# A change to a kernel

A Trainium2 kernel in Tile for eight cores. Each change is traced through the code before it is run; then its result is given, and at the end why.

## The inputs

From the reference program:

~~~python
kernel_name = 'mk_conv_seq_d2_conv_nchw1024_r2_ce673d'
~~~

The reference program's inputs, by name, type and shape, before any split over the cores:

~~~text
x: bfloat16 [32, 512, 14, 14]
L0_conv_w1: bfloat16 [128, 512, 1, 1]
L0_conv_b1: bfloat16 [128]
L0_conv_g1: bfloat16 [128]
L0_conv_be1: bfloat16 [128]
L0_conv_w2: bfloat16 [128, 128, 3, 3]
L0_conv_b2: bfloat16 [128]
L0_conv_g2: bfloat16 [128]
L0_conv_be2: bfloat16 [128]
L0_conv_w3: bfloat16 [512, 128, 1, 1]
L0_conv_b3: bfloat16 [512]
L0_conv_g3: bfloat16 [512]
L0_conv_be3: bfloat16 [512]
L0_conv_residual_scale: bfloat16 [1]
L1_conv_w1: bfloat16 [128, 512, 1, 1]
L1_conv_w2: bfloat16 [128, 128, 3, 3]
L1_conv_w3: bfloat16 [512, 128, 1, 1]
L1_conv_bias1b: bfloat16 [1]
L1_conv_bias2a: bfloat16 [1]
L1_conv_bias2b: bfloat16 [1]
L1_conv_bias3a: bfloat16 [1]
L1_conv_bias3b: bfloat16 [1]
L1_conv_rscale: bfloat16 [1]
L1_conv_rbias: bfloat16 [1]
~~~

## The kernel

This version passes the check below.

~~~python
from contextlib import ExitStack
import numpy as np
import concourse.bass as bass
import concourse.tile as tile
from concourse import mybir
from concourse.libnrt import (
    PhysicalAddress,
    get_dma_mask_from_physical,
    logical_to_physical_core_id,
)
BF = mybir.dt.bfloat16
F32 = mybir.dt.float32
ACTF = mybir.ActivationFunctionType
ALU = mybir.AluOpType
AX = mybir.AxisListType
ET = mybir.EngineType
N_CORES = 8
IMGS = 4
HW = 196
NJ = 4
NPIX = 32 * HW
EPS = 1e-5
def input_shard_spec():
    return {"x": (("core_a", "core_b", "hbm"), None, None, None)}
def kernel(tc, ins, outs):
    nc = tc.nc
    out = outs[0]
    x = ins["x"]
    GROUPS = [list(range(N_CORES))]
    const = np.zeros((128, 136), np.float32)
    const[:, :128] = np.eye(128)
    for r in range(16):
        if r % 2 == 0:
            const[r, 128] = 1.0 / NPIX
            const[r, 129] = -1.0 / NPIX
        else:
            const[r, 130] = 1.0 / NPIX
    const[16, 130] = 1.0
    for r in range(32):
        const[r, 131] = 1.0 / NPIX
        const[r, 132 + r % 4] = 1.0 / NPIX
    const[32, 132:136] = 1.0
    const_dram = nc.inline_tensor(const)
    with ExitStack() as ctx:
        sb = ctx.enter_context(tc.sbuf_pool(name="sb", bufs=1))
        ps = ctx.enter_context(tc.psum_pool(name="ps", bufs=1))
        def bank(i, name, shape=(128, 512), dt=F32):
            return ps.tile(list(shape), dt, tag=f"b{i}", bufs=1, name=name)
        xs = [sb.tile([128, NJ, HW], BF, name=f"x{n}") for n in range(IMGS)]
        w1n = [sb.tile([128, 512], BF, name=f"w1n{l}") for l in range(2)]
        w2n = [sb.tile([128, 1152], BF, name=f"w2n{l}") for l in range(2)]
        w3n = [sb.tile([128, 512], BF, name=f"w3n{l}") for l in range(2)]
        cst = sb.tile([128, 136], F32, name="cst")
        identb = sb.tile([128, 128], BF, name="identb")
        gb = sb.tile([128, 12], BF, name="gb")
        gf = sb.tile([128, 12], F32, name="gf")
        scal = sb.tile([1, 8], BF, name="scal")
        ones = sb.tile([1, 128], BF, name="ones")
        junk = sb.tile([128, 512], BF, name="junk")
        junkv = sb.tile([128, 512], BF, name="junkv")
        recv = [sb.tile([17, 128], F32, name=f"recv{k}") for k in range(2)]
        recvm = sb.tile([32, 128], F32, name="recvm")
        recvq = sb.tile([33, 128], F32, name="recvq")
        slots = sb.tile([128, 28, NJ * HW], BF, name="slots")
        def col(name):
            return ins[name].rearrange("(p o) -> p o", o=1)
        def load_x(eng, n):
            eng.dma_start(
                out=xs[n][:].rearrange("p j f -> p (j f)"),
                in_=x[n].rearrange("(p j) h w -> p (j h w)", p=128),
            )
        def load_w(eng, l, which):
            if which == 3:
                eng.dma_start(
                    out=w3n[l][:],
                    in_=ins[f"L{l}_conv_w3"].rearrange("(p j) i h w -> p (j i h w)", j=NJ),
                )
            else:
                t = (w1n if which == 1 else w2n)[l]
                eng.dma_start(
                    out=t[:], in_=ins[f"L{l}_conv_w{which}"].rearrange("o i h w -> o (i h w)")
                )
        for t in recv:
            nc.vector.memset(t[:], EPS)
        nc.vector.memset(recvq[:], EPS)
        nc.gpsimd.memset(identb[:], 1.0)
        nc.gpsimd.affine_select(
            out=identb[:], in_=identb[:], compare_op=ALU.is_equal, fill=0.0, base=0,
            pattern=[[-1, 128]], channel_multiplier=1,
        )
        load_w(nc.sync, 0, 1)
        load_x(nc.scalar, 0)
        load_x(nc.sync, 1)
        load_x(nc.scalar, 2)
        load_x(nc.sync, 3)
        nc.gpsimd.dma_start(out=cst[:], in_=const_dram[:, :])
        load_w(nc.sync, 0, 2)
        load_w(nc.sync, 0, 3)
        for c, nm in enumerate(["L0_conv_g1", "L0_conv_be1", "L0_conv_g2", "L0_conv_be2"]):
            nc.sync.dma_start(out=gb[:, c : c + 1], in_=col(nm))
        for c, nm in enumerate(["L0_conv_g3", "L0_conv_be3"]):
            nc.sync.dma_start(
                out=gb[:, 4 + 4 * c : 8 + 4 * c], in_=ins[nm].rearrange("(p j) -> p j", j=NJ)
            )
        SC = [
            "L0_conv_residual_scale",
            "L1_conv_bias1b",
            "L1_conv_bias2a",
            "L1_conv_bias2b",
            "L1_conv_bias3a",
            "L1_conv_bias3b",
            "L1_conv_rscale",
            "L1_conv_rbias",
        ]
        for c, nm in enumerate(SC):
            nc.sync.dma_start(out=scal[:, c : c + 1], in_=col(nm))
        a1p = [sb.tile([128, 16, 16], BF, name=f"a1p{n}") for n in range(IMGS)]
        c1p = [sb.tile([128, 16, 16], BF, name=f"c1p{n}") for n in range(IMGS)]
        w1t = [sb.tile([128, NJ, 128], BF, name=f"w1t{l}") for l in range(2)]
        w2t = [sb.tile([128, 9, 128], BF, name=f"w2t{l}") for l in range(2)]
        w3t = [sb.tile([128, NJ, 128], BF, name=f"w3t{l}") for l in range(2)]
        sc = sb.tile([128, 8], F32, name="sc")
        sp = sb.tile([128, 2], F32, name="sp")
        g3 = sb.tile([128, 8], F32, name="g3")
        lb = sb.tile([128, 4], F32, name="lb")
        qa = sb.tile([128, 4], F32, name="qa")
        qb = sb.tile([128, 4], F32, name="qb")
        tiny = sb.tile([128, 2], F32, name="tiny")
        w1v = [w1n[l][:].rearrange("o (p j) -> o j p", j=NJ) for l in range(2)]
        w2v = [w2n[l][:].rearrange("o (i t) -> o t i", t=9) for l in range(2)]
        w3v = [w3n[l][:].rearrange("p (j i) -> p j i", j=NJ) for l in range(2)]
        with tc.collective(
            replica_groups=GROUPS,
            shared_outs=[
                recv[0][0:16, :], recv[1][0:16, :], recvm[:], recvq[0:32, :], slots[:],
            ],
            sems=4 + IMGS,
        ) as cc, tc.manual_schedule(engines={ET.PE, ET.Activation, ET.DVE}):
            nc.vector.memset(junk[:], 0.0)
            nc.vector.memset(ones[:], 1.0)
            nc.vector.memset(qb[:], 0.0)
            nc.vector.memset(tiny[:], 1.0)
            for t in a1p + c1p:
                nc.gpsimd.memset(t[:], 0.0)
            nc.scalar.activation(tiny[:, 1:2], tiny[:, 0:1], ACTF.Exp)
            def warm(p, k):
                for _ in range(k):
                    nc.tensor.matmul(
                        p[:, :], lhsT=junk[:, :128], rhs=junk[:], start=True, stop=True
                    )
            def transp(b, views, dst, engs):
                pt = bank(b, f"tr{nc.next_id()}", (128, 8, 128), BF)
                for i, v in enumerate(views):
                    nc.tensor.transpose(pt[:, i, :], v, identb[:])
                nb = len(views)
                if engs == "v":
                    nc.vector.tensor_copy(dst, pt[:, :nb, :])
                else:
                    nc.scalar.copy(dst, pt[:, :nb, :])
            def exchange(k, rows_ps, rsb, dst, np_):
                nc.vector.tensor_copy(rsb[:], rows_ps)
                inc = cc.remote_dma_broadcast_einops(
                    dst, rsb[:], remote_sem=cc.sems[k], repeat="R p c -> S (R p) c"
                )
                return inc
            def bn_params(k, inc, gcol, bcol, red):
                cc.wait_inc(cc.sems[k], inc, acquire=[recv[k][0:16, :]])
                nc.tensor.matmul(
                    red[:, 0:3], lhsT=recv[k][:], rhs=cst[0:17, 128:131], start=True, stop=True
                )
                pr = sb.tile([128, 8], F32, name=f"pr{k}")
                v, nmg, r, s, b, l = (pr[:, i : i + 1] for i in range(6))
                nc.vector.tensor_scalar(
                    out=v, in0=red[:, 0:1], scalar1=red[:, 1:2], scalar2=red[:, 2:3],
                    op0=ALU.mult, op1=ALU.add,
                )
                nc.vector.tensor_tensor(out=nmg, in0=red[:, 1:2], in1=gcol, op=ALU.mult)
                nc.scalar.activation(l, v, ACTF.Ln)
                nc.scalar.activation(r, l, ACTF.Exp, scale=-0.5)
                nc.vector.tensor_tensor(out=s, in0=r, in1=gcol, op=ALU.mult)
                nc.vector.tensor_scalar(
                    out=b, in0=r, scalar1=nmg, scalar2=bcol, op0=ALU.mult, op1=ALU.add
                )
                return s, b
            def sq_sum(p, st, n):
                nc.vector.reduce_sum(out=st[:, 0, n : n + 1], in_=p[:, :HW], axis=AX.X)
                nc.scalar.activation(
                    junkv[:, :HW], p[:, :HW], ACTF.Square, accum_out=st[:, 1, n : n + 1]
                )
            def rows_of(rows, st):
                for n in range(IMGS):
                    nc.tensor.matmul(
                        rows[0:2, :128], lhsT=st[:, :, n], rhs=cst[:, :128],
                        start=n == 0, stop=n == IMGS - 1,
                    )
            y1 = [bank(n, f"y1_{n}") for n in range(IMGS)]
            warm(y1[3], 4)
            transp(6, [w1v[0][:, j, :] for j in (0, 1)], w1t[0][:, 0:2, :], "v")
            transp(5, [w1v[0][:, j, :] for j in (2, 3)], w1t[0][:, 2:4, :], "a")
            st1 = sb.tile([128, 2, IMGS], F32, name="st1")
            rows1 = bank(7, "rows1")
            for n in range(IMGS):
                for j in range(NJ):
                    nc.tensor.matmul(
                        y1[n][:, :HW], lhsT=w1t[0][:, j, :], rhs=xs[n][:, j, :],
                        start=j == 0, stop=j == NJ - 1,
                    )
                if n < IMGS - 1:
                    warm(y1[3], 1)
                sq_sum(y1[n], st1, n)
            tr = bank(6, "trw2a", (128, 8, 128), BF)
            tr2 = bank(5, "trw2b", (128, 8, 128), BF)
            for t in range(5):
                nc.tensor.transpose(tr[:, t, :], w2v[0][:, t, :], identb[:])
            rows_of(rows1, st1)
            rsb1 = sb.tile([2, 128], F32, name="rsb1")
            inc = exchange(0, rows1[0:2, :128], rsb1, recv[0][0:16, :], 2)
            for t in range(5, 9):
                nc.tensor.transpose(tr2[:, t - 5, :], w2v[0][:, t, :], identb[:])
            nc.scalar.copy(w2t[0][:, 0:5, :], tr[:, 0:5, :])
            nc.vector.tensor_copy(w2t[0][:, 5:9, :], tr2[:, 0:4, :])
            tr3 = bank(4, "trw3", (128, 8, 128), BF)
            for j in range(NJ):
                nc.tensor.transpose(tr3[:, j, :], w3v[0][:, j, :], identb[:])
            nc.vector.tensor_copy(gf[:], gb[:])
            nc.scalar.copy(w3t[0][:], tr3[:, 0:4, :])
            wb = bank(6, "warm1")
            warm(wb, 5)
            red1 = bank(7, "red1")
            s1, b1 = bn_params(0, inc, gf[:, 0:1], gf[:, 1:2], red1)
            for w in (1, 2, 3):
                t = {1: w1n, 2: w2n, 3: w3n}[w][1]
                nc.gpsimd.tensor_copy(t[0:1, 0:1], b1[0:1, :])
                load_w(nc.sync, 1, w)
            def norm_relu(eng, dst, src, s, b, tmp, accum=None):
                if eng == "a":
                    nc.scalar.activation(dst, src, ACTF.Relu, bias=b, scale=s, accum_out=accum)
                else:
                    nc.vector.tensor_scalar(
                        out=tmp, in0=src, scalar1=s, scalar2=b, op0=ALU.mult, op1=ALU.add
                    )
            def img(ap):
                return ap.rearrange("p (h w) -> p h w", h=14)
            for n in range(IMGS):
                src = y1[n][:, :HW]
                if n % 2 == 0:
                    nc.scalar.activation(
                        a1p[n][:, 1:15, 1:15], img(src), ACTF.Relu, bias=b1, scale=s1
                    )
                else:
                    tmp = sb.tile([128, HW], F32, name=f"t1_{n}")
                    nc.vector.tensor_scalar(
                        out=tmp[:], in0=src, scalar1=s1, scalar2=b1, op0=ALU.mult, op1=ALU.add
                    )
                    nc.vector.tensor_scalar(
                        out=a1p[n][:, 1:15, 1:15], in0=img(tmp[:]), scalar1=0.0, scalar2=None,
                        op0=ALU.max,
                    )
            st2 = sb.tile([128, 2, IMGS], F32, name="st2")
            y2 = [bank(b, f"y2_{n}") for n, b in enumerate((4, 5, 0, 1))]
            rows2 = bank(7, "rows2")
            for n in range(IMGS):
                for t in range(9):
                    dy, dx = divmod(t, 3)
                    nc.tensor.matmul(
                        y2[n][:, :HW], lhsT=w2t[0][:, t, :],
                        rhs=a1p[n][:, dy : dy + 14, dx : dx + 14],
                        start=t == 0, stop=t == 8,
                    )
                sq_sum(y2[n], st2, n)
                if n == 1:
                    scp = bank(6, "scp", (128, 8))
                    nc.tensor.matmul(scp[:], lhsT=ones[:], rhs=scal[:], start=True, stop=True)
                    nc.vector.tensor_copy(sc[:], scp[:])
            tr = bank(6, "trw1", (128, 8, 128), BF)
            for j in range(NJ):
                nc.tensor.transpose(tr[:, j, :], w1v[1][:, j, :], identb[:])
            rows_of(rows2, st2)
            rsb2 = sb.tile([2, 128], F32, name="rsb2")
            inc = exchange(1, rows2[0:2, :128], rsb2, recv[1][0:16, :], 2)
            nc.vector.tensor_copy(w1t[1][:], tr[:, 0:4, :])
            tr = bank(2, "trw2c", (128, 8, 128), BF)
            tr2 = bank(3, "trw2d", (128, 8, 128), BF)
            for t in range(5):
                nc.tensor.transpose(tr[:, t, :], w2v[1][:, t, :], identb[:])
            for t in range(5, 9):
                nc.tensor.transpose(tr2[:, t - 5, :], w2v[1][:, t, :], identb[:])
            nc.scalar.activation(sp[:, 0:1], sc[:, 0:1], ACTF.Abs)
            nc.scalar.activation(sp[:, 0:1], sp[:, 0:1], ACTF.Exp, scale=-1.0)
            nc.scalar.activation(sp[:, 0:1], sp[:, 0:1], ACTF.Ln, bias=1.0)
            nc.scalar.copy(w2t[1][:, 0:5, :], tr[:, 0:5, :])
            nc.vector.tensor_copy(w2t[1][:, 5:9, :], tr2[:, 0:4, :])
            nc.vector.tensor_scalar(
                out=sp[:, 1:2], in0=sc[:, 0:1], scalar1=0.0, scalar2=sp[:, 0:1],
                op0=ALU.max, op1=ALU.add,
            )
            nc.vector.tensor_scalar(
                out=g3[:], in0=gf[:, 4:12], scalar1=sp[:, 1:2], scalar2=None, op0=ALU.mult
            )
            wb = bank(6, "warm2")
            warm(wb, 5)
            red2 = bank(7, "red2")
            s2, b2 = bn_params(1, inc, gf[:, 2:3], gf[:, 3:4], red2)
            xb = [sb.tile([128, 2, HW], F32, name=f"xb{n}") for n in range(IMGS)]
            for n in range(IMGS):
                for j in range(2):
                    nc.gpsimd.tensor_scalar(
                        out=xb[n][:, j, :], in0=xs[n][:, j, :], scalar1=g3[:, 4 + j : 5 + j],
                        scalar2=None, op0=ALU.add,
                    )
            a2 = sb.tile([128, IMGS, HW], BF, name="a2")
            asum = sb.tile([128, IMGS], F32, name="asum")
            zer = sb.tile([128, HW], BF, name="zer")
            nc.gpsimd.memset(zer[:], 0.0)
            def act2(n, eng):
                src = y2[n][:, :HW]
                if eng == "a":
                    nc.scalar.activation(
                        a2[:, n, :], src, ACTF.Relu, bias=b2, scale=s2,
                        accum_out=asum[:, n : n + 1],
                    )
                else:
                    tmp = sb.tile([128, HW], F32, name=f"t2_{n}")
                    nc.vector.tensor_scalar(
                        out=tmp[:], in0=src, scalar1=s2, scalar2=b2, op0=ALU.mult, op1=ALU.add
                    )
                    nc.vector.scalar_tensor_tensor(
                        out=a2[:, n, :], in0=tmp[:], scalar=0.0, in1=zer[:], op0=ALU.max,
                        op1=ALU.add, accum_out=asum[:, n : n + 1],
                    )
            act2(2, "a")
            act2(3, "v")
            act2(0, "a")
            act2(1, "v")
            y3b = {(1, 0): 2, (1, 1): 3, (1, 2): 6, (1, 3): 0, (0, 0): 1, (0, 1): 4, (0, 2): 5, (0, 3): 0}
            bn = sb.tile([128, 2, 4, 3], F32, name="bn")
            rowm = bank(7, "rowm")
            rsm = sb.tile([4, 128], F32, name="rsm")
            for c in (1, 0):
                for j in (0, 2, 1, 3):
                    p = bank(y3b[c, j], f"y3_{c}_{j}")
                    nc.tensor.matmul(
                        p[:, : 2 * HW], lhsT=w3t[0][:, j, :], rhs=a2[:, 2 * c : 2 * c + 2, :],
                        start=True, stop=True,
                    )
                    if j < 2:
                        nc.vector.bn_stats(out=bn[:, j, 2 * c : 2 * c + 2, :], in_=p[:, : 2 * HW])
                    else:
                        dst = qa if c == 1 else qb
                        nc.scalar.activation(
                            junkv[:, : 2 * HW], p[:, : 2 * HW], ACTF.Square,
                            accum_out=dst[:, j : j + 1],
                        )
                if c == 1:
                    nc.tensor.matmul(
                        rowm[0:4, :128], lhsT=asum[:], rhs=cst[:, :128], start=True, stop=True
                    )
                    incm = exchange(2, rowm[0:4, :128], rsm, recvm[:], 4)
            nc.vector.scalar_tensor_tensor(
                out=bn[:, :, :, 0], in0=bn[:, :, :, 1], scalar=float(HW), in1=bn[:, :, :, 1],
                op0=ALU.mult, op1=ALU.mult,
            )
            nc.vector.tensor_reduce(
                out=qa[:, 0:2], in_=bn[:, :, :, 0::2], axis=AX.XY, op=ALU.add
            )
            rowq = bank(7, "rowq")
            nc.tensor.matmul(rowq[0:4, :128], lhsT=qa[:], rhs=cst[:, :128], start=True, stop=False)
            nc.tensor.matmul(rowq[0:4, :128], lhsT=qb[:], rhs=cst[:, :128], start=False, stop=True)
            rsq = sb.tile([4, 128], F32, name="rsq")
            incq = exchange(3, rowq[0:4, :128], rsq, recvq[0:32, :], 4)
            cc.wait_inc(cc.sems[2], incm, acquire=[recvm[:]])
            ma = bank(2, "ma")
            nc.tensor.matmul(ma[:, 0:1], lhsT=recvm[:], rhs=cst[0:32, 131:132], start=True, stop=True)
            mf = sb.tile([128, 4], F32, name="mf")
            mh = sb.tile([128, 3], BF, name="mh")
            nc.vector.tensor_copy(mf[:, 0:1], ma[:, 0:1])
            nc.vector.tensor_copy(mh[:, 0:1], mf[:, 0:1])
            a2c = sb.tile([128, IMGS, HW], BF, name="a2c")
            nc.vector.tensor_scalar(
                out=a2c[:, 0, :], in0=a2[:, 0, :], scalar1=mf[:, 0:1], scalar2=None, op0=ALU.subtract
            )
            nc.vector.tensor_tensor(out=mf[:, 1:2], in0=mf[:, 0:1], in1=mh[:, 0:1], op=ALU.subtract)
            nc.vector.tensor_copy(mh[:, 1:2], mf[:, 1:2])
            nc.vector.tensor_tensor(out=mf[:, 2:3], in0=mf[:, 1:2], in1=mh[:, 1:2], op=ALU.subtract)
            nc.vector.tensor_copy(mh[:, 2:3], mf[:, 2:3])
            SET = [(0, 3, 6, 7), (1, 4, 5, 2)]
            y3c = {}
            def Y(n):
                for h in range(2):
                    p = bank(SET[n % 2][h], f"y3c_{n}_{h}")
                    y3c[n, h] = p
                    for jj in range(2):
                        nc.tensor.matmul(
                            p[:, jj * HW : (jj + 1) * HW], lhsT=w3t[0][:, 2 * h + jj, :],
                            rhs=a2c[:, n, :], start=True, stop=True,
                        )
            Y(0)
            m3p = bank(2, "m3p")
            for j in range(NJ):
                nc.tensor.matmul(
                    m3p[:, 3 * j : 3 * j + 3], lhsT=w3t[0][:, j, :], rhs=mh[:], start=True, stop=True
                )
            nm3 = sb.tile([128, NJ], F32, name="nm3")
            msq = sb.tile([128, NJ], F32, name="msq")
            nc.vector.tensor_reduce(
                out=nm3[:], in_=m3p[:, 0:12].rearrange("p (j k) -> p j k", k=3), axis=AX.X, op=ALU.add
            )
            nc.vector.tensor_tensor(out=msq[:], in0=nm3[:], in1=nm3[:], op=ALU.mult)
            nc.vector.tensor_scalar(
                out=a2c[:, 1:4, :], in0=a2[:, 1:4, :], scalar1=mf[:, 0:1], scalar2=None,
                op0=ALU.subtract,
            )
            tr = bank(5, "trw3b", (128, 8, 128), BF)
            for j in range(NJ):
                nc.tensor.transpose(tr[:, j, :], w3v[1][:, j, :], identb[:])
            nc.scalar.copy(w3t[1][:], tr[:, 0:4, :])
            nc.gpsimd.tensor_tensor(out=lb[:, 0:1], in0=sc[:, 1:2], in1=sc[:, 2:3], op=ALU.add)
            nc.gpsimd.tensor_tensor(out=lb[:, 1:2], in0=sc[:, 3:4], in1=sc[:, 4:5], op=ALU.add)
            nc.gpsimd.tensor_tensor(out=lb[:, 2:3], in0=sc[:, 5:6], in1=sc[:, 6:7], op=ALU.mult)
            nc.gpsimd.tensor_tensor(out=lb[:, 2:3], in0=lb[:, 2:3], in1=sc[:, 7:8], op=ALU.add)
            wb = bank(4, "warm3")
            warm(wb, 4)
            cc.wait_inc(cc.sems[3], incq, acquire=[recvq[0:32, :]])
            red3 = bank(7, "red3")
            nc.tensor.matmul(
                red3[:, 0:4], lhsT=recvq[:], rhs=cst[0:33, 132:136], start=True, stop=True
            )
            v3 = sb.tile([128, NJ], F32, name="v3")
            l3 = sb.tile([128, NJ], F32, name="l3")
            r3 = sb.tile([128, NJ], F32, name="r3")
            s3 = sb.tile([128, NJ], F32, name="s3")
            nc.vector.tensor_tensor(out=v3[:], in0=red3[:, 0:4], in1=msq[:], op=ALU.subtract)
            nc.scalar.activation(l3[:], v3[:], ACTF.Ln)
            nc.scalar.activation(r3[:], l3[:], ACTF.Exp, scale=-0.5)
            nc.vector.tensor_tensor(out=s3[:], in0=r3[:], in1=g3[:, 0:4], op=ALU.mult)
            x1 = [sb.tile([128, NJ, HW], BF, name=f"x1_{n}") for n in range(IMGS)]
            c2 = [sb.tile([128, HW], BF, name=f"c2_{n}") for n in range(IMGS)]
            os_ = [sb.tile([128, NJ, HW], BF, name=f"o{n}") for n in range(IMGS)]
            c1b, c2b, c3b = {}, {}, {}
            def X(n):
                t01 = sb.tile([128, 2, HW], F32, tag="t01", bufs=2, name=f"t01_{n}")
                t23 = sb.tile([128, 2, HW], BF, tag="t23", bufs=2, name=f"t23_{n}")
                u23 = sb.tile([128, 2, HW], BF, tag="u23", bufs=2, name=f"u23_{n}")
                for jj in range(2):
                    v = slice(jj * HW, (jj + 1) * HW)
                    nc.vector.scalar_tensor_tensor(
                        out=t01[:, jj, :], in0=y3c[n, 0][:, v], scalar=s3[:, jj : jj + 1],
                        in1=xb[n][:, jj, :], op0=ALU.mult, op1=ALU.add,
                    )
                    nc.scalar.activation(
                        t23[:, jj, :], y3c[n, 1][:, v], ACTF.Identity,
                        bias=g3[:, 6 + jj : 7 + jj], scale=s3[:, 2 + jj : 3 + jj],
                    )
                nc.scalar.activation(x1[n][:, 0:2, :], t01[:], ACTF.Relu)
                nc.vector.tensor_tensor(out=u23[:], in0=t23[:], in1=xs[n][:, 2:4, :], op=ALU.add)
                nc.vector.tensor_scalar(
                    out=x1[n][:, 2:4, :], in0=u23[:], scalar1=0.0, scalar2=None, op0=ALU.max
                )
            def C1(n):
                p = bank(SET[n % 2][0], f"c1_{n}")
                c1b[n] = p
                for j in range(NJ):
                    nc.tensor.matmul(
                        p[:, :HW], lhsT=w1t[1][:, j, :], rhs=x1[n][:, j, :],
                        start=j == 0, stop=j == NJ - 1,
                    )
            def EV1(n):
                nc.scalar.activation(
                    c1p[n][:, 1:15, 1:15], img(c1b[n][:, :HW]), ACTF.Identity, bias=lb[:, 0:1]
                )
            def ID(n):
                for h in range(2):
                    p = bank(SET[n % 2][2 + h], f"c3_{n}_{h}")
                    c3b[n, h] = p
                    nc.tensor.matmul(
                        p[:, : 2 * HW], lhsT=identb[:], rhs=x1[n][:, 2 * h : 2 * h + 2, :],
                        start=True, stop=False,
                    )
            def C2(n):
                p = bank(SET[n % 2][1], f"c2b_{n}")
                c2b[n] = p
                for t in range(9):
                    dy, dx = divmod(t, 3)
                    nc.tensor.matmul(
                        p[:, :HW], lhsT=w2t[1][:, t, :], rhs=c1p[n][:, dy : dy + 14, dx : dx + 14],
                        start=t == 0, stop=t == 8,
                    )
            def EV2(n):
                nc.vector.tensor_scalar(
                    out=c2[n][:], in0=c2b[n][:, :HW], scalar1=lb[:, 1:2], scalar2=sc[:, 6:7],
                    op0=ALU.add, op1=ALU.mult,
                )
            def C3(n):
                for h in range(2):
                    for jj in range(2):
                        nc.tensor.matmul(
                            c3b[n, h][:, jj * HW : (jj + 1) * HW], lhsT=w3t[1][:, 2 * h + jj, :],
                            rhs=c2[n][:], start=False, stop=jj == 1,
                        )
            def OUT(n):
                nc.scalar.activation(
                    os_[n][:, 0:2, :], c3b[n, 0][:, : 2 * HW].rearrange("p (j f) -> p j f", j=2),
                    ACTF.Relu, bias=lb[:, 2:3],
                )
                nc.vector.tensor_scalar(
                    out=os_[n][:, 2:4, :],
                    in0=c3b[n, 1][:, : 2 * HW].rearrange("p (j f) -> p j f", j=2),
                    scalar1=lb[:, 2:3], scalar2=0.0, op0=ALU.add, op1=ALU.max,
                )
            X(0); C1(0); Y(1); ID(0); EV1(0); X(1); C2(0); C1(1); ID(1); EV2(0); C3(0); OUT(0)
            EV1(1); Y(2); C2(1); X(2); EV2(1); C1(2); ID(2); C3(1); OUT(1)
            EV1(2); Y(3); C2(2); X(3); EV2(2); C1(3); ID(3); C3(2); OUT(2)
            EV1(3); C2(3); EV2(3); C3(3); OUT(3)
            def rank_pa(arm, r):
                base = arm.logical - arm.logical % N_CORES
                phys = logical_to_physical_core_id(base + r, arm.node_id_4, trn_type="TRN2")
                return phys, PhysicalAddress.from_phys(phys, node_id=arm.node_id_4)
            for arm in tc.SwitchCoreId([ET.Pool]):
                me = arm.logical % N_CORES
                p0, pa0 = rank_pa(arm, 0)
                if me == 0:
                    tot = sum(
                        get_dma_mask_from_physical(rank_pa(arm, r)[0], p0).bit_count()
                        for r in range(1, N_CORES)
                    )
                    for n in range(IMGS):
                        cc.wait_inc(
                            cc.sems[4 + n], tot, acquire=[slots[:, 7 * n : 7 * n + 7, :]]
                        )
                else:
                    mask = get_dma_mask_from_physical(arm.pa.phys, p0)
                    for n in range(IMGS):
                        cc.remote_dma(
                            slots[:, 7 * n + me - 1, :],
                            os_[n][:].rearrange("p j f -> p (j f)"),
                            remote_sem=cc.sems[4 + n],
                            pid=pa0.pnc,
                            routing_id=pa0.rid,
                            dma_engine_mask=mask,
                        )
            pid = nc.sync.partition_id()
            with tc.If(pid == 0):
                for n in range(IMGS):
                    nc.sync.dma_start(
                        out=out[n].rearrange("(p j) h w -> p (j h w)", p=128),
                        in_=os_[n][:].rearrange("p j f -> p (j f)"),
                    )
                for n in range(IMGS):
                    for r in range(1, N_CORES):
                        nc.sync.dma_start(
                            out=out[4 * r + n].rearrange("(p j) h w -> p (j h w)", p=128),
                            in_=slots[:, 7 * n + r - 1, :],
                        )
~~~

## The check

Each version is built for the chip and then run in the instruction-level simulator with its race detector on. The run must end, and the outputs must be finite and agree with the reference within bounds. A version can fail by a data race, a semaphore race, a deadlock, NaN or inf, wrong values, a read of memory that it has not written, or a refusal by the build. The simulator fills memory that was never written with NaN and refuses most reads of bytes that still belong to an earlier tile. Tile gives a tile its slot at its first write; tiles of one tag take their slots in the order in which the code first writes them, while other ready work may be reordered; a deadlock over slots is found when the kernel is built.

## Change 1, to the kernel above

~~~diff
--- before.py
+++ after.py
@@ -47,15 +47,17 @@
         def bank(i, name, shape=(128, 512), dt=F32):
             return ps.tile(list(shape), dt, tag=f"b{i}", bufs=1, name=name)
         xs = [sb.tile([128, NJ, HW], BF, name=f"x{n}") for n in range(IMGS)]
-        w1n = [sb.tile([128, 512], BF, name=f"w1n{l}") for l in range(2)]
-        w2n = [sb.tile([128, 1152], BF, name=f"w2n{l}") for l in range(2)]
-        w3n = [sb.tile([128, 512], BF, name=f"w3n{l}") for l in range(2)]
+        wl1 = sb.tile([128, 2176], BF, name="wl1")
+        w1n = [sb.tile([128, 512], BF, name="w1n0")[:], wl1[:, 0:512]]
+        w2n = [sb.tile([128, 1152], BF, name="w2n0")[:], wl1[:, 512:1664]]
+        w3n = [sb.tile([128, 512], BF, name="w3n0")[:], wl1[:, 1664:2176]]
         cst = sb.tile([128, 136], F32, name="cst")
         identb = sb.tile([128, 128], BF, name="identb")
         gb = sb.tile([128, 12], BF, name="gb")
         gf = sb.tile([128, 12], F32, name="gf")
         scal = sb.tile([1, 8], BF, name="scal")
         ones = sb.tile([1, 128], BF, name="ones")
+        rsc = sb.tile([1, 1], BF, name="rsc")
         junk = sb.tile([128, 512], BF, name="junk")
         junkv = sb.tile([128, 512], BF, name="junkv")
         recv = [sb.tile([17, 128], F32, name=f"recv{k}") for k in range(2)]
@@ -72,13 +74,13 @@
         def load_w(eng, l, which):
             if which == 3:
                 eng.dma_start(
-                    out=w3n[l][:],
+                    out=w3n[l],
                     in_=ins[f"L{l}_conv_w3"].rearrange("(p j) i h w -> p (j i h w)", j=NJ),
                 )
             else:
                 t = (w1n if which == 1 else w2n)[l]
                 eng.dma_start(
-                    out=t[:], in_=ins[f"L{l}_conv_w{which}"].rearrange("o i h w -> o (i h w)")
+                    out=t, in_=ins[f"L{l}_conv_w{which}"].rearrange("o i h w -> o (i h w)")
                 )
         for t in recv:
             nc.vector.memset(t[:], EPS)
@@ -90,6 +92,7 @@
         )
         load_w(nc.sync, 0, 1)
         load_x(nc.scalar, 0)
+        nc.sync.dma_start(out=rsc[:], in_=col("L0_conv_residual_scale"))
         load_x(nc.sync, 1)
         load_x(nc.scalar, 2)
         load_x(nc.sync, 3)
@@ -103,7 +106,6 @@
                 out=gb[:, 4 + 4 * c : 8 + 4 * c], in_=ins[nm].rearrange("(p j) -> p j", j=NJ)
             )
         SC = [
-            "L0_conv_residual_scale",
             "L1_conv_bias1b",
             "L1_conv_bias2a",
             "L1_conv_bias2b",
@@ -113,7 +115,7 @@
             "L1_conv_rbias",
         ]
         for c, nm in enumerate(SC):
-            nc.sync.dma_start(out=scal[:, c : c + 1], in_=col(nm))
+            nc.sync.dma_start(out=scal[:, c + 1 : c + 2], in_=col(nm))
         a1p = [sb.tile([128, 16, 16], BF, name=f"a1p{n}") for n in range(IMGS)]
         c1p = [sb.tile([128, 16, 16], BF, name=f"c1p{n}") for n in range(IMGS)]
         w1t = [sb.tile([128, NJ, 128], BF, name=f"w1t{l}") for l in range(2)]
@@ -126,23 +128,25 @@
         qa = sb.tile([128, 4], F32, name="qa")
         qb = sb.tile([128, 4], F32, name="qb")
         tiny = sb.tile([128, 2], F32, name="tiny")
-        w1v = [w1n[l][:].rearrange("o (p j) -> o j p", j=NJ) for l in range(2)]
-        w2v = [w2n[l][:].rearrange("o (i t) -> o t i", t=9) for l in range(2)]
-        w3v = [w3n[l][:].rearrange("p (j i) -> p j i", j=NJ) for l in range(2)]
+        w1v = [w1n[l].rearrange("o (p j) -> o j p", j=NJ) for l in range(2)]
+        w2v = [w2n[l].rearrange("o (i t) -> o t i", t=9) for l in range(2)]
+        w3v = [w3n[l].rearrange("p (j i) -> p j i", j=NJ) for l in range(2)]
         with tc.collective(
             replica_groups=GROUPS,
             shared_outs=[
                 recv[0][0:16, :], recv[1][0:16, :], recvm[:], recvq[0:32, :], slots[:],
             ],
             sems=4 + IMGS,
-        ) as cc, tc.manual_schedule(engines={ET.PE, ET.Activation, ET.DVE}):
+        ) as cc, tc.manual_schedule(engines={ET.PE, ET.Activation, ET.DVE, ET.Pool}):
             nc.vector.memset(junk[:], 0.0)
+            zer = sb.tile([128, HW], BF, name="zer")
+            nc.gpsimd.memset(zer[:], 0.0)
             nc.vector.memset(ones[:], 1.0)
             nc.vector.memset(qb[:], 0.0)
             nc.vector.memset(tiny[:], 1.0)
             for t in a1p + c1p:
                 nc.gpsimd.memset(t[:], 0.0)
-            nc.scalar.activation(tiny[:, 1:2], tiny[:, 0:1], ACTF.Exp)
+            nc.scalar.preload_act_table_set("natural_log_exp_and_others")
             def warm(p, k):
                 for _ in range(k):
                     nc.tensor.matmul(
@@ -197,6 +201,16 @@
             warm(y1[3], 4)
             transp(6, [w1v[0][:, j, :] for j in (0, 1)], w1t[0][:, 0:2, :], "v")
             transp(5, [w1v[0][:, j, :] for j in (2, 3)], w1t[0][:, 2:4, :], "a")
+            rsp = bank(7, "rsp", (128, 1))
+            nc.tensor.matmul(rsp[:], lhsT=ones[:], rhs=rsc[:], start=True, stop=True)
+            nc.scalar.activation(sp[:, 0:1], rsp[:], ACTF.Abs)
+            nc.vector.tensor_copy(sp[:, 1:2], rsp[:])
+            nc.scalar.activation(sp[:, 0:1], sp[:, 0:1], ACTF.Exp, scale=-1.0)
+            nc.scalar.activation(sp[:, 0:1], sp[:, 0:1], ACTF.Ln, bias=1.0)
+            nc.vector.tensor_scalar(
+                out=sp[:, 1:2], in0=sp[:, 1:2], scalar1=0.0, scalar2=sp[:, 0:1],
+                op0=ALU.max, op1=ALU.add,
+            )
             st1 = sb.tile([128, 2, IMGS], F32, name="st1")
             rows1 = bank(7, "rows1")
             for n in range(IMGS):
@@ -223,14 +237,25 @@
             for j in range(NJ):
                 nc.tensor.transpose(tr3[:, j, :], w3v[0][:, j, :], identb[:])
             nc.vector.tensor_copy(gf[:], gb[:])
+            nc.vector.tensor_scalar(
+                out=g3[:], in0=gf[:, 4:12], scalar1=sp[:, 1:2], scalar2=None, op0=ALU.mult
+            )
+            xb = [sb.tile([128, 2, HW], F32, name=f"xb{n}") for n in range(IMGS)]
+            def fold(n):
+                for j in range(2):
+                    nc.gpsimd.tensor_scalar(
+                        out=xb[n][:, j, :], in0=xs[n][:, j, :], scalar1=g3[:, 4 + j : 5 + j],
+                        scalar2=None, op0=ALU.add,
+                    )
+            fold(0)
+            fold(1)
             nc.scalar.copy(w3t[0][:], tr3[:, 0:4, :])
             wb = bank(6, "warm1")
-            warm(wb, 5)
+            warm(wb, 3)
             red1 = bank(7, "red1")
             s1, b1 = bn_params(0, inc, gf[:, 0:1], gf[:, 1:2], red1)
+            nc.vector.tensor_copy(wl1[0:1, 0:1665:832], s1[0:1, :].to_broadcast([1, 3]))
             for w in (1, 2, 3):
-                t = {1: w1n, 2: w2n, 3: w3n}[w][1]
-                nc.gpsimd.tensor_copy(t[0:1, 0:1], b1[0:1, :])
                 load_w(nc.sync, 1, w)
             def norm_relu(eng, dst, src, s, b, tmp, accum=None):
                 if eng == "a":
@@ -270,14 +295,23 @@
                 sq_sum(y2[n], st2, n)
                 if n == 1:
                     scp = bank(6, "scp", (128, 8))
-                    nc.tensor.matmul(scp[:], lhsT=ones[:], rhs=scal[:], start=True, stop=True)
-                    nc.vector.tensor_copy(sc[:], scp[:])
+                    nc.tensor.matmul(scp[:, 1:8], lhsT=ones[:], rhs=scal[:, 1:8], start=True, stop=True)
+                    nc.vector.tensor_copy(sc[:, 1:8], scp[:, 1:8])
+                    for o, a, b, op in ((0, 1, 2, ALU.add), (1, 3, 4, ALU.add), (2, 5, 6, ALU.mult)):
+                        nc.gpsimd.tensor_tensor(
+                            out=lb[:, o : o + 1], in0=sc[:, a : a + 1], in1=sc[:, b : b + 1], op=op
+                        )
+                    nc.gpsimd.tensor_tensor(
+                        out=lb[:, 2:3], in0=lb[:, 2:3], in1=sc[:, 7:8], op=ALU.add
+                    )
             tr = bank(6, "trw1", (128, 8, 128), BF)
             for j in range(NJ):
                 nc.tensor.transpose(tr[:, j, :], w1v[1][:, j, :], identb[:])
             rows_of(rows2, st2)
             rsb2 = sb.tile([2, 128], F32, name="rsb2")
             inc = exchange(1, rows2[0:2, :128], rsb2, recv[1][0:16, :], 2)
+            fold(2)
+            fold(3)
             nc.vector.tensor_copy(w1t[1][:], tr[:, 0:4, :])
             tr = bank(2, "trw2c", (128, 8, 128), BF)
             tr2 = bank(3, "trw2d", (128, 8, 128), BF)
@@ -285,33 +319,14 @@
                 nc.tensor.transpose(tr[:, t, :], w2v[1][:, t, :], identb[:])
             for t in range(5, 9):
                 nc.tensor.transpose(tr2[:, t - 5, :], w2v[1][:, t, :], identb[:])
-            nc.scalar.activation(sp[:, 0:1], sc[:, 0:1], ACTF.Abs)
-            nc.scalar.activation(sp[:, 0:1], sp[:, 0:1], ACTF.Exp, scale=-1.0)
-            nc.scalar.activation(sp[:, 0:1], sp[:, 0:1], ACTF.Ln, bias=1.0)
             nc.scalar.copy(w2t[1][:, 0:5, :], tr[:, 0:5, :])
             nc.vector.tensor_copy(w2t[1][:, 5:9, :], tr2[:, 0:4, :])
-            nc.vector.tensor_scalar(
-                out=sp[:, 1:2], in0=sc[:, 0:1], scalar1=0.0, scalar2=sp[:, 0:1],
-                op0=ALU.max, op1=ALU.add,
-            )
-            nc.vector.tensor_scalar(
-                out=g3[:], in0=gf[:, 4:12], scalar1=sp[:, 1:2], scalar2=None, op0=ALU.mult
-            )
             wb = bank(6, "warm2")
-            warm(wb, 5)
+            warm(wb, 3)
             red2 = bank(7, "red2")
             s2, b2 = bn_params(1, inc, gf[:, 2:3], gf[:, 3:4], red2)
-            xb = [sb.tile([128, 2, HW], F32, name=f"xb{n}") for n in range(IMGS)]
-            for n in range(IMGS):
-                for j in range(2):
-                    nc.gpsimd.tensor_scalar(
-                        out=xb[n][:, j, :], in0=xs[n][:, j, :], scalar1=g3[:, 4 + j : 5 + j],
-                        scalar2=None, op0=ALU.add,
-                    )
             a2 = sb.tile([128, IMGS, HW], BF, name="a2")
             asum = sb.tile([128, IMGS], F32, name="asum")
-            zer = sb.tile([128, HW], BF, name="zer")
-            nc.gpsimd.memset(zer[:], 0.0)
             def act2(n, eng):
                 src = y2[n][:, :HW]
                 if eng == "a":
@@ -363,26 +378,25 @@
             nc.vector.tensor_reduce(
                 out=qa[:, 0:2], in_=bn[:, :, :, 0::2], axis=AX.XY, op=ALU.add
             )
+            cc.wait_inc(cc.sems[2], incm, acquire=[recvm[:]])
+            ma = bank(2, "ma")
+            nc.tensor.matmul(ma[:, 0:1], lhsT=recvm[:], rhs=cst[0:32, 131:132], start=True, stop=True)
             rowq = bank(7, "rowq")
             nc.tensor.matmul(rowq[0:4, :128], lhsT=qa[:], rhs=cst[:, :128], start=True, stop=False)
             nc.tensor.matmul(rowq[0:4, :128], lhsT=qb[:], rhs=cst[:, :128], start=False, stop=True)
+            mf = sb.tile([128, 2], F32, name="mf")
+            mh = sb.tile([128, 3], BF, name="mh")
+            nc.vector.tensor_copy(mh[:, 0:1], ma[:, 0:1])
+            nc.vector.tensor_copy(mf[:, 0:1], ma[:, 0:1])
             rsq = sb.tile([4, 128], F32, name="rsq")
             incq = exchange(3, rowq[0:4, :128], rsq, recvq[0:32, :], 4)
-            cc.wait_inc(cc.sems[2], incm, acquire=[recvm[:]])
-            ma = bank(2, "ma")
-            nc.tensor.matmul(ma[:, 0:1], lhsT=recvm[:], rhs=cst[0:32, 131:132], start=True, stop=True)
-            mf = sb.tile([128, 4], F32, name="mf")
-            mh = sb.tile([128, 3], BF, name="mh")
-            nc.vector.tensor_copy(mf[:, 0:1], ma[:, 0:1])
-            nc.vector.tensor_copy(mh[:, 0:1], mf[:, 0:1])
+            nc.vector.tensor_tensor(out=mh[:, 1:2], in0=mf[:, 0:1], in1=mh[:, 0:1], op=ALU.subtract)
+            nc.vector.tensor_tensor(out=mf[:, 1:2], in0=mf[:, 0:1], in1=mh[:, 0:1], op=ALU.subtract)
+            nc.vector.tensor_tensor(out=mh[:, 2:3], in0=mf[:, 1:2], in1=mh[:, 1:2], op=ALU.subtract)
             a2c = sb.tile([128, IMGS, HW], BF, name="a2c")
             nc.vector.tensor_scalar(
                 out=a2c[:, 0, :], in0=a2[:, 0, :], scalar1=mf[:, 0:1], scalar2=None, op0=ALU.subtract
             )
-            nc.vector.tensor_tensor(out=mf[:, 1:2], in0=mf[:, 0:1], in1=mh[:, 0:1], op=ALU.subtract)
-            nc.vector.tensor_copy(mh[:, 1:2], mf[:, 1:2])
-            nc.vector.tensor_tensor(out=mf[:, 2:3], in0=mf[:, 1:2], in1=mh[:, 1:2], op=ALU.subtract)
-            nc.vector.tensor_copy(mh[:, 2:3], mf[:, 2:3])
             SET = [(0, 3, 6, 7), (1, 4, 5, 2)]
             y3c = {}
             def Y(n):
@@ -414,12 +428,8 @@
             for j in range(NJ):
                 nc.tensor.transpose(tr[:, j, :], w3v[1][:, j, :], identb[:])
             nc.scalar.copy(w3t[1][:], tr[:, 0:4, :])
-            nc.gpsimd.tensor_tensor(out=lb[:, 0:1], in0=sc[:, 1:2], in1=sc[:, 2:3], op=ALU.add)
-            nc.gpsimd.tensor_tensor(out=lb[:, 1:2], in0=sc[:, 3:4], in1=sc[:, 4:5], op=ALU.add)
-            nc.gpsimd.tensor_tensor(out=lb[:, 2:3], in0=sc[:, 5:6], in1=sc[:, 6:7], op=ALU.mult)
-            nc.gpsimd.tensor_tensor(out=lb[:, 2:3], in0=lb[:, 2:3], in1=sc[:, 7:8], op=ALU.add)
             wb = bank(4, "warm3")
-            warm(wb, 4)
+            warm(wb, 2)
             cc.wait_inc(cc.sems[3], incq, acquire=[recvq[0:32, :]])
             red3 = bank(7, "red3")
             nc.tensor.matmul(
@@ -545,7 +555,6 @@
                         out=out[n].rearrange("(p j) h w -> p (j h w)", p=128),
                         in_=os_[n][:].rearrange("p j f -> p (j f)"),
                     )
-                for n in range(IMGS):
                     for r in range(1, N_CORES):
                         nc.sync.dma_start(
                             out=out[4 * r + n].rearrange("(p j) h w -> p (j h w)", p=128),
~~~

### Trace

1. Hunks, in order.
- The layer-1 weights become views of one tile `wl1` [128, 2176] BF. `w1n`, `w2n`, `w3n` now hold APs. `rsc` [1,1] is new.
- `load_w` drops `[:]`. A DMA fills `rsc`.
- `SC` loses its first name and its column is `c + 1`.
- `w1v`, `w2v`, `w3v` rearrange the APs.
- `ET.Pool` joins the manual schedule, `zer` moves to the front, and a table preload replaces the tiny Exp.
- `rsp` takes bank 7, and the `sp` chain moves before `rows1`.
- `g3` and `xb` move up, with `fold(0..1)` early and `fold(2..3)` after exchange 1. Warm counts shrink.
- One strided DVE copy into `wl1` replaces three Pool copies.
- `scp`/`sc` use columns 1:8, and the `lb` arithmetic moves to n == 1.
- The wait on `sems[2]` and `ma` (bank 2) move before `rowq`. `mf` becomes [128,2].
- The output loops merge.

2. View widths. 0:512 is 512, 512:1664 is 1152, and 1664:2176 is 512, equal to the old tiles. `"o (i t) -> o t i"` with t=9 gives i=128. Layer 0 uses `sb.tile(...)[:]`, an AP over its own tile. No `w?n[...]` subscript of the old tile kind remains, since the Pool loop that used `t[0:1, 0:1]` is removed.

3. Gate copy. `wl1[0:1, 0:1665:832]` gives elements 0, 832, 1664: the first in w1's range, the second in w2's (512..1663), the third at w3's start. The count is 3, matching `to_broadcast([1, 3])`. Each later DMA overwrites exactly one of these, so each has a write-after-write edge to the copy. Could the s1 value survive? Each DMA covers its full range and is ordered after the copy, so the value is replaced. The transposes of `w1v[1]` and the rest read DMA-written bytes. `s1` is an AP of `pr0`, written by DVE before this copy, with a semaphore supplied by Tile. Both operands start at partition 0.

4. `scal`. Seven names, c=0..6, fill columns 1..7. First: bias1b to 1. Middle: bias3a to 4 (c=3 is bias2b to column 4 on a recount of the list: bias1b, bias2a, bias2b, bias3a, bias3b, rscale, rbias).

5. Correction of step 4's middle trip: c=2 is bias2b to column 3, c=3 is bias3a to column 4, c=5 is rscale to column 6, c=6 is rbias to column 7. In the old list, with index 0 the residual scale, these sat at the same columns. Column 0 is now never written. Is it read? The matmul uses `scal[:, 1:8]` into `scp[:, 1:8]`, the copy uses 1:8, and the old reads of `sc[:, 0:1]` are deleted. `EV2` reads `sc[:, 6:7]`, which is written. No unwritten read.

6. `rsp`. lhsT `ones` [1,128], rhs `rsc` [1,1], both BF, out [128,1] F32: legal. `ones` is memset by DVE at the top of the block, and `rsc` by DMA. Readers are ACT Abs and DVE `tensor_copy` on the same bank. Two readers in one bank are a collision on silicon, but Tile orders same-bank accesses by two engines. Abs writes `sp[:, 0:1]` and the copy writes `sp[:, 1:2]`. Then come Exp, Ln, and max(x,0)+ln(1+exp(-|x|)): softplus, as before.

7. Can bank 7 lock? `rows1` is first written in `rows_of`. `rsp`'s readers stand earlier on ACT and DVE than the `sq_sum` calls that `rows_of` needs. ACT order: w1t copy, Abs, Exp, Ln, squares. DVE order: w1t copy, sp copy, softplus, sums. The softplus op waits on Ln, which waits on Abs and Exp only. There is no cycle.

8. Preload. Abs, Square, Relu, Identity and Copy are cheap fillers present in every set by the Trainium skill's page "ScalarE: Activation LUTs", and exp and ln share the named set. `tiny` is now written and never read, which is harmless. The method's definition is not printed.

9. `g3` at the new place: `gf` is copied from `gb` on DVE just before, with `sp[:, 1:2]` ready since step 6. `fold(0)` on Pool reads `xs[0]` and `g3[:, 4:6]`, all SBUF. `fold(3)` follows exchange 1. All of `xb` is written before `X(0)`. The helper closes over `xb`, defined the line above. `zer` is defined in the outer function before `act2` reads it.

10. Pool in program order: zer, a1p and c1p memsets, any Pool-issued sends of exchange 0, folds 0 and 1, `lb`, exchange 1, folds 2 and 3, exchanges 2 and 3, the final arms. Does a Pool item wait on something that needs a later Pool item? Folds 0 and 1 need `g3`, hence `sp` and DMAs only. `lb` needs `sc`, from PE at n==1 of conv 2, which needs exchange 0 (already before) and a1p memsets (before). Exchange 1 needs `rows2` only. Exchange 2 needs `asum`, from `act2`, which needs `zer` and exchange 1. The chain runs forward. The engine carrying `cc.wait_inc` and any ready signals is not printed, but each wait k stands after send k in every rank's program, and send k needs nothing that waits for wait k.

11. `lb` arithmetic: (0,1,2) add, (1,3,4) add, (2,5,6) mult, then + column 7: identical. The second op on `lb[:, 2:3]` touches the same partitions per Q7 core. Loop names `a, b, op` hide no outer name that is used later.

12. Moved wait. Every rank sends exchange 2 before waiting on `sems[2]`, and exchange 3 follows. Could peers block? Rank A's send of 2 depends on nothing from sem 2, so all arrive. `ma` takes bank 2 after `y3_1_0`, whose reader is the `bn_stats` already issued. `rowq` takes bank 7 after `rowm`, copied in exchange 2. DVE runs the `ma` copies before the `rsq` copy, and PE runs `ma` before `rowq`: consistent. `acquire=[recvm[:]]` still precedes the read.

13. Split of the mean. Old: mf1 = mf0 - mh0, mh1 = bf(mf1), mf2 = mf1 - mh1, mh2 = bf(mf2). New: mh1 = bf(mf0 - mh0), mf1 the same difference in F32, mh2 = bf(mf1 - mh1). With fp32 compute inside DVE the values match. `mf` needs columns 0 and 1 only. No op takes two PSUM inputs.

14. Warm counts only change throwaway matmuls; each `wb` is still written. Output loops: for n=0, out[0] then out[4r+0], r=1..7; for n=3 out[3] and out[31]. 32 disjoint images, each slot read after the Pool `acquire` of `7n:7n+7`.

15. Weighing. No fault is found. The riskiest new element is Pool in the manual order together with the collective and the core switch, and the forward chain of step 10 closes the visible part. The riskiest new access is the strided write into `wl1`, closed by `load_w(nc.sync, 1, w)` covering each element. The remaining doubt is a builder refusal of something unseen. The forecast is that the version passes.

Verdict before the run: it passes the check (chance of passing: 83 in 100).

### Result

The version passed the check.

## Why change 1 passed

A near version read memory that it had not written, or went out of bounds:

~~~text
concourse.bass_interp.WorkerFailure: Worker process crashed during simulation: 1 (exit code 1), 2 (exit code 1), 3 (exit code 1), 4 (exit code 1), 5 (exit code 1), 6 (exit code 1), 7 (exit code 1), 8 (exit code 1)
Worker 1 raised RuntimeError: Attempt to read data for sbuf tensor scal_113 (id: 18) accessed memory that's partially uninitialized
(The other workers' errors are in this exception's `raised`, and on stderr.)
~~~

From that version to this one:

~~~diff
--- before.py
+++ after.py
@@ -296,6 +296,6 @@
                 if n == 1:
                     scp = bank(6, "scp", (128, 8))
-                    nc.tensor.matmul(scp[:], lhsT=ones[:], rhs=scal[:], start=True, stop=True)
-                    nc.vector.tensor_copy(sc[:], scp[:])
+                    nc.tensor.matmul(scp[:, 1:8], lhsT=ones[:], rhs=scal[:, 1:8], start=True, stop=True)
+                    nc.vector.tensor_copy(sc[:, 1:8], scp[:, 1:8])
                     for o, a, b, op in ((0, 1, 2, ALU.add), (1, 3, 4, ALU.add), (2, 5, 6, ALU.mult)):
                         nc.gpsimd.tensor_tensor(
~~~

The easiest place to break is column 0 of `scal`. The change removes `"L0_conv_residual_scale"` from `SC` and loads the seven remaining names into `scal[:, c + 1 : c + 2]`, c = 0 to 6. Columns 1 to 7 are therefore written and column 0 has no writer. The residual scale now arrives in `rsc`, is broadcast into `rsp`, and feeds `sp` from there.

The line that keeps this right is `nc.tensor.matmul(scp[:, 1:8], lhsT=ones[:], rhs=scal[:, 1:8], ...)`, followed by the copy `sc[:, 1:8]` from `scp[:, 1:8]`. Of the later users, the `lb` operations read columns 1 to 7 and `EV2` reads `sc[:, 6:7]`. The former readers of `sc[:, 0:1]`, the Abs activation and the `tensor_scalar` for `sp[:, 1:2]`, are deleted.

The near version kept `rhs=scal[:]`, which takes all eight columns, and stopped with `Attempt to read data for sbuf tensor scal_113 (id: 18) accessed memory that's partially uninitialized`. The message names the tensor but not the instruction. That matmul is the only reader of `scal` and the differing lines narrow it, so it is the cause. In the older kernel the full read was sound because its eight names filled columns 0 to 7. The rule, that a matmul's read may cover only written bytes, comes from the check's description and the message.

The trace in hindsight. The forecast was right. Step 5 decided it: it noticed that column 0 "is now never written" and closed the doubt with the `scal[:, 1:8]` matmul and the matching copy. Step 4 is false in "c=3 is bias2b to column 4". The index c=2 is bias2b, to column 3, and c=3 is bias3a, to column 4, as step 5 corrects. Step 8 is false in crediting Square to the Trainium skill's page "ScalarE: Activation LUTs": the page names relu, copy, identity and abs as present in every set. Step 10 rested partly on unprinted collective code, and `cc.wait_inc` by default holds no engine. For the same reason step 14 is inexact in "the Pool `acquire`": the declaration in the Pool arm runs nothing on Pool, and it is the later reads of the slots that wait for the count. The pass settles, for the simulator, the builder's acceptance of the preload and of Pool in the manual schedule. The chip was not run.

To carry over. When an entry is taken out of a table that fills a tile column by column, list the columns still written and check that every whole-tile read of that tile, and every reader of its copies, was narrowed to them.
